# A change to a kernel

A Trainium2 kernel in raw Bass. Each change is traced through the code before it is run; then its result is given, and at the end why.

## The inputs

From the reference program:

~~~python
kernel_name = 'mk_flamingo_gated_d1_seqx_r2_6b4097'
~~~

The reference program's inputs, by name, type and shape:

~~~text
x: float32 [16, 224, 512]
ctx_768: float32 [16, 750, 384]
mask_BxS2_bk0: bool [16, 750]
g_xattn: float32 [1]
g_ffn: float32 [1]
L0_xattn_W_q: float32 [512, 512]
L0_xattn_W_k: float32 [384, 512]
L0_xattn_W_v: float32 [384, 512]
L0_xattn_W_o: float32 [512, 512]
L0_xattn_b_o: float32 [512]
L0_ffn_w1: float32 [2048, 512]
L0_ffn_b1: float32 [2048]
L0_ffn_w2: float32 [512, 2048]
L0_ffn_b2: float32 [512]
~~~

## The kernel

This version passes the check below. Parts that the changes do not touch are left out, as marked.

~~~python
from contextlib import ExitStack
import concourse.bass as bass
from concourse import mybir
from concourse.alu_op_type import AluOpType as ALU
ACT = mybir.ActivationFunctionType
AX = mybir.AxisListType
F32 = mybir.dt.float32
F16 = mybir.dt.float16
BF16 = mybir.dt.bfloat16
U8 = mybir.dt.uint8
NB = 16
TQ = 224
HT = TQ // 2
D = 512
KD = D // 128
J = 750
CH = J // 2
NT = 6
KT = J // NT
CD = 384
KC = CD // 128
H = 8
DH = 64
NP = H // 2
NU = 2 * H
F = 2048
KF = F // 128
NF = F // 512
PROBS = 4
WCH = 1024
NW = D * F // 128 // WCH
STAGES = 3
WS = 64.0
QSCALE = -(DH ** -0.5) / WS
BIG = 1e30
MAGIC = 12582912.0
QMAX = 127.0
EPS = 1e-5
CLIP = 1e-5
STAGE = {}
for _k in ("LC", "LX", "N1", "XN"):
    STAGE[_k] = 2
for _k in ("LM", "CX", "XT", "Q", "QL", "V", "K", "KL", "MB"):
    STAGE[_k] = 1
for _k in ("S", "E", "R", "T", "PV", "PL", "LR", "XB"):
    STAGE[_k] = 0
for _k in ("O", "L2", "L3", "L4", "XQ", "F1", "GE", "GS", "GM", "G2", "GI", "G3", "HT", "F2"):
    STAGE[_k] = -1
STAGE["PW"] = "projection weights"
STAGE["WA"] = "weight sums"
STAGE["WG"] = STAGE["WM"] = STAGE["WQ"] = "weight rounding"
STAGE_OF_ITEM = {("S", 0): 1, ("S", 1): 1, ("E", 0): 1, ("E", 1): 1, ("R", 0): 1, ("PV", NP - 1): -1,
                 ("PL", NP - 1): -1}
def stage(kind, n):
    return STAGE_OF_ITEM.get((kind, n), STAGE[kind])
SLOTS = [
    [("S", 2), ("R", 1), ("PV", 3), ("T", 0), ("LM", 0), ("PL", 3), ("XT", 0), ("E", 2), ("XT", 1), ("CX", 0),
     ("CX", 1)],
    [("S", 3), ("R", 2), ("T", 1), ("CX", 2), ("O", 0), ("Q", 0), ("LX", 0), ("PW", 0), ("E", 3), ("QL", 0),
     ("L2", 0)],
    [("S", 4), ("R", 3), ("T", 2), ("O", 1), ("LC", 0), ("L3", 0), ("E", 4), ("K", 0), ("L4", 0), ("KL", 0),
     ("PW", 1)],
    [("S", 5), ("R", 4), ("T", 3), ("K", 1), ("V", 0), ("E", 5), ("KL", 1), ("L2", 1)],
    [("S", 6), ("R", 5), ("XQ", 0), ("PV", 0), ("T", 4), ("F1", 0), ("E", 6), ("PL", 0), ("F1", 1), ("L3", 1),
     ("LR", 0)],
    [("S", 7), ("R", 6), ("T", 5), ("F1", 2), ("F1", 3), ("E", 7), ("GE", 0), ("L4", 1), ("V", 1), ("N1", 0)],
    [("S", 8), ("R", 7), ("T", 6), ("K", 2), ("XQ", 1), ("E", 8), ("KL", 2), ("GM", 0), ("Q", 1), ("QL", 1),
     ("XN", 0), ("PW", 2), ("PW", 3)],
    [("S", 9), ("R", 8), ("T", 7), ("V", 2), ("GS", 0), ("E", 9), ("K", 3), ("KL", 3), ("G2", 0)],
    [("S", 10), ("R", 9), ("PV", 1), ("T", 8), ("GI", 0), ("V", 3), ("E", 10), ("PL", 1)],
    [("S", 11), ("R", 10), ("T", 9), ("G3", 0), ("K", 4), ("F1", 4), ("E", 11), ("KL", 4), ("F1", 5),
     ("XB", 0)],
    [("S", 12), ("R", 11), ("T", 10), ("HT", 0), ("HT", 1), ("F1", 6), ("F1", 7), ("E", 12), ("GE", 1),
     ("V", 4), ("XB", 1)],
    [("S", 13), ("R", 12), ("T", 11), ("V", 5), ("GM", 1), ("E", 13), ("Q", 2), ("QL", 2)],
    [("S", 14), ("R", 13), ("PV", 2), ("T", 12), ("GS", 1), ("K", 5), ("E", 14), ("KL", 5), ("PL", 2),
     ("G2", 1)],
    [("S", 15), ("R", 14), ("T", 13), ("MB", 0), ("GI", 1), ("F2", 0), ("E", 15)],
    [("S", 0), ("R", 15), ("T", 14), ("G3", 1), ("K", 6), ("E", 0), ("Q", 3), ("KL", 6), ("QL", 3)],
    [("S", 1), ("R", 0), ("T", 15), ("HT", 2), ("HT", 3), ("K", 7), ("KL", 7), ("E", 1), ("F2", 1)],
]
ITEMS = []
for _n, _slot in enumerate(SLOTS):
    ITEMS += _slot + [("WA", _n)]
    ITEMS += [("WG", 0)] if _n == 0 else [("WM", 0)] if _n == 1 else [("WQ", _n - 2)] if _n < 14 else \
        [("WQ", 2 * _n - 16), ("WQ", 2 * _n - 15)]
TAIL = [
    ("PV", 3), ("PL", 3), ("O", 0), ("L2", 0), ("O", 1), ("L3", 0), ("L4", 0), ("XQ", 0), ("F1", 0), ("F1", 1),
    ("F1", 2), ("F1", 3), ("GE", 0), ("L2", 1), ("L3", 1), ("L4", 1), ("GM", 0), ("GS", 0), ("XQ", 1),
    ("F1", 4), ("F1", 5), ("G2", 0), ("GI", 0), ("F1", 6), ("F1", 7), ("GE", 1), ("G3", 0), ("HT", 0),
    ("HT", 1), ("GM", 1), ("GS", 1), ("G2", 1), ("GI", 1), ("G3", 1), ("F2", 0), ("HT", 2), ("HT", 3),
    ("F2", 1),
]
GROUPS = [item for item in ITEMS if item[0] in ("O", "XT", "V", "XQ", "F1", "PV", "Q", "K", "HT", "F2")]
RING = 4
BANK = {item: n % RING for n, item in enumerate(GROUPS)}
PER_BATCH = {
    "scores": NU, "turned": 2 * NU, "weighted": NP, "k_proj": 2 * NP, "v_proj": NT, "x_turned": 2,
    "q_proj": NP, "o_proj": 2, "xq_turned": 2, "hidden": 2 * NF, "h_turned": 4, "ffn_out": 2,
    "row_min": NU, "recips": NU, "pt_even": NU, "k_lo": 2 * NP, "q_lo": NP, "xt_lo": 2, "attn_lo": NP,
    "x_stats": 2, "x_mean": 2, "x_norm": 2, "x2": 2, "x2_stats": 2, "x2_mean": 2, "x2_cent": 2, "x2_max": 2,
    "x2_amp": 2, "x2_scale": 2, "x2_rec": 2, "x2_mult": 2, "x2_int": 2, "xq": 2, "xq_t": 2, "h_lin": 2 * NF,
# ... lines 103 to 107 left out
}
def last_user(group, items, before):
    for g in reversed(items[:items.index(group)]):
        if BANK.get(g) == BANK[group]:
            return g, 0
    for g in reversed(before):
        if BANK.get(g) == BANK[group]:
            return g, -1
    return None, 0
READ_BY = {
    "O": lambda n: ("x2", n), "XT": lambda n: ("xt_lo", n), "V": lambda n: ("v_out", n),
    "XQ": lambda n: ("xq_t", n), "F1": lambda n: ("h_lin", n), "PV": lambda n: ("attn_lo", n),
    "Q": lambda n: ("q_lo", n), "K": lambda n: ("k_lo", n),
    "HT": lambda n: (("ht_even", "ht_odd")[n % 2], n // 2), "F2": lambda n: ("y", n),
}
FULL = (2, 1, 0, -1)
def items_of(i):
    once = {-2: "projection weights", -1: "weight sums", 0: "weight rounding"}
    return TAIL if i == NB else [item for item in ITEMS if stage(*item) == once.get(i) or
                                 stage(*item) in FULL and 0 <= i + stage(*item) < NB]
STEADY = [item for item in ITEMS if stage(*item) in FULL]
LOOP_FROM, LOOP_TO = 2, NB - 2
def build(nc, x_d, ctx_d, mask_d, gx_d, gf_d, wq_d, wk_d, wv_d, wo_d, bo_d, w1_d, b1_d, w2_d, b2_d, out_d):
    with ExitStack() as stack:
        def sb(name, shape, dt):
            return stack.enter_context(nc.sbuf_tensor(name, shape, dt))
        def psum(name, shape, dt):
            return stack.enter_context(nc.psum_tensor(name, shape, dt))
        def sem(name):
            return stack.enter_context(nc.semaphore("s_" + name))
# ... lines 138 to 142 left out
        ones = sb("ones", [128, 128], F32)
        half_neg = sb("half_neg", [128, 2], F32)
        wq = sb("wq", [128, 2, KD, D], F16)
        wk = sb("wk", [128, 2, KC, D], F16)
        wv = sb("wv", [128, 2, KC, D], F16)
        wo = sb("wo", [128, 2, KD, D], F16)
        w1 = sb("w1", [128, KD * F], BF16)
        w2 = sb("w2", [128, KF * D], BF16)
        w1v = w1[:, :].rearrange("p (k f) -> p k f", k=KD)
        w2v = w2[:, :].rearrange("p (k n) -> p k n", k=KF)
        b1 = sb("b1", [HT, F], F32)
        gbo = sb("gbo", [HT, D], F32)
        gb2 = sb("gb2", [HT, D], F32)
        gate = sb("gate", [HT, 2], F32)
        tgate = sb("tgate", [HT, 2], F32)
        gx_ws = sb("gx_ws", [HT, 1], F32)
# ... lines 159 to 161 left out
        wthr = sb("wthr", [128, 4], F32)
# ... lines 163 to 192 left out
        h_sb = sb("h_sb", [128, F], F32)
        hq = sb("hq", [128, F], BF16)
        hqt = sb("hqt", [128, KF, HT], BF16)
# ... lines 196 to 199 left out
        tail_xqt = xt[:, :, :, :].rearrange("p a k q -> p (a k q)").bitcast(BF16)[:, 0:KD * HT]\
            .rearrange("p (k q) -> p k q", q=HT)
        def ffn_buffers(i, half):
            if i_is(i, NB) and half == 1:
                return tail_h, tail_hq, tail_hqt, tail_xqt
            return h_sb, hq, hqt, xqt
        s = {name: sem(name) for name in PER_BATCH}
        d_ctx, d_mask, d_x = sem("d_ctx"), sem("d_mask"), sem("d_x")
        d_k = [sem(f"d_k{n}") for n in range(NP)]
        d_q = [sem(f"d_q{n}") for n in range(NP)]
        d_res = [sem(f"d_res{n}") for n in range(2)]
        d_out = [sem(f"d_out{n}") for n in range(2)]
        d_w = [sem(f"d_w{n}") for n in range(4)]
        d_bias = sem("d_bias")
        d_chunk = [sem(f"d_chunk{n}") for n in range(STAGES)]
        passed = sem("passed")
        consts = sem("consts")
        zeroed = sem("zeroed")
        whi = sem("whi")
        wready = sem("wready")
        gates = sem("gates")
        gscale = sem("gscale")
        gbias = sem("gbias")
        w_abs = sem("w_abs")
        w_sum = sem("w_sum")
        w_total = sem("w_total")
        w_mean = sem("w_mean")
        w_thr = sem("w_thr")
        w_neg = sem("w_neg")
        w_quant = sem("w_quant")
        def count(name, b, n):
            return b * PER_BATCH[name] + (n + 1)
        def need(eng, name, b, n):
            value = count(name, b, n)
            if not isinstance(value, int) or value > 0:
                eng.wait_ge(s[name], value)
        def need_dma(eng, sm, times, b, parity=None):
            value = (b + 1) * (16 * times) if parity is None else (b - parity) * (8 * times) + 16 * times
            if not isinstance(value, int) or value > 0:
                eng.wait_ge(sm, value)
        def settle(eng):
            eng.sem_inc(passed, 1)
        def need_bank(pe, item, i, items, before):
            last, back = last_user(item, items, before)
            if last is not None:
                name, n = READ_BY[last[0]](last[1])
                need(pe, name, i + back + stage(*last), n)
        def bodies(eng, emit):
            for i in range(-2, LOOP_FROM):
                emit(i, i % 2, items_of(i), items_of(i - 1))
            with eng.Fori(LOOP_FROM // 2, LOOP_TO // 2) as twice:
                emit(twice * 2, 0, STEADY, STEADY)
                emit(twice * 2 + 1, 1, STEADY, STEADY)
            for i in range(LOOP_TO, NB + 1):
                emit(i, i % 2, items_of(i), items_of(i - 1))
        stage_q = h_sb[:, :].rearrange("p (k n) -> p k n", k=KD)
        stage_k = xr[:, :, :, :].rearrange("p a b n -> p (a b) n")[:, 0:KC, :]
        stage_v = v_sb[:, 1, 0:KC, :]
        stage_o = pt[:, :, :, :].rearrange("p a t q -> p (a t q)")[:, 0:KD * D].rearrange("p (k n) -> p k n", k=KD)
        SPLITS = [(wq, stage_q, wq_d), (wk, stage_k, wk_d), (wv, stage_v, wv_d), (wo, stage_o, wo_d)]
        USES_W = {"Q": 1, "K": 2, "V": 3, "O": 4}
        def chunk_stage(n):
            if n % STAGES < 2:
                return h_sb[:, (n % STAGES) * WCH:(n % STAGES + 1) * WCH]
            return xr[:, 1, :, :].rearrange("p a n -> p (a n)")
        def chunk_of(w_1, w_2, n):
            return (w_1, w_2)[n // NW][:, (n % NW) * WCH:(n % NW + 1) * WCH]
        block = stack.enter_context(nc.Block())
        @block.sync
        def _(sp):
            def emit(i, par, items, before):
                for kind, n in items:
                    if kind == "PW":
                        _, staged, dram = SPLITS[n]
                        sp.dma_start(staged, dram[:, :, :]).then_inc(d_w[n], 16)
                        continue
                    if kind in ("WA", "WQ"):
                        first = 0 if n == 0 and kind == "WA" else n + STAGES - 1
                        for m in range(first, n + STAGES):
                            if kind == "WA" and m == 0:
                                sp.wait_ge(wready, 2)
                            if kind == "WA" and m >= 2 * NW:
                                sp.wait_ge(w_abs, m - STAGES + 1)
                                sp.dma_start(chunk_stage(m), chunk_of(w1_d, w2_d, m - 2 * NW))\
                                    .then_inc(d_chunk[m % STAGES], 16)
                            elif kind == "WA":
                                if m >= STAGES:
                                    sp.wait_ge(w_abs, m - STAGES + 1)
                                sp.dma_start(chunk_stage(m), chunk_of(w1_d, w2_d, m))\
                                    .then_inc(d_chunk[m % STAGES], 16)
                            elif m < 2 * NW:
                                if m == STAGES - 1:
                                    sp.wait_ge(w_abs, 2 * NW)
                                else:
                                    sp.wait_ge(w_quant, m - STAGES + 1)
                                sp.dma_start(chunk_stage(m + 2 * NW), chunk_of(w1_d, w2_d, m))\
                                    .then_inc(d_chunk[(m + 2 * NW) % STAGES], 16)
                        continue
                    if kind in ("WM", "WG"):
                        continue
                    b = i + stage(kind, n)
                    p = (par + stage(kind, n)) % 2
                    if kind == "LC":
                        need(sp, "ctx_lo", b - 1, KC - 1)
                        settle(sp)
# ... lines 305 to 309 left out
                    elif kind == "LM":
                        need(sp, "mask_bias", b - 1, 0)
                        settle(sp)
                        sp.dma_start(mask[:, :], mask_d[b, :].partition_broadcast(HT)).then_inc(d_mask, 16)
                    elif kind == "LR":
                        if i_is(i, 1):
                            sp.wait_ge(w_quant, 2 * NW)
                        need_dma(sp, d_out[p], 2, b - 2, p)
                        settle(sp)
# ... lines 319 to 328 left out
                    elif kind == "KL" and n % 2 == 1:
# ... lines 330 to 334 left out
                        for e in range(2):
                            for part in range(2):
                                sp.dma_start(k_st[part * DH:(part + 1) * DH, 2 * j + e, :],
                                             k_nat[e * DH:(e + 1) * DH, part, :]).then_inc(d_k[j], 16)
                    elif kind == "F2":
                        need(sp, "y", b, n)
                        settle(sp)
                        sp.dma_start(out_d[b, :, n, :], xr[0:HT, p, n, :]).then_inc(d_out[p], 16)
                if i_is(i, -2):
                    sp.dma_start(gate[:, 0:1], gx_d[:].partition_broadcast(HT)).then_inc(d_bias, 16)
                    sp.dma_start(gate[:, 1:2], gf_d[:].partition_broadcast(HT)).then_inc(d_bias, 16)
                    sp.dma_start(gbo[:, :], bo_d[:].partition_broadcast(HT)).then_inc(d_bias, 16)
                    sp.dma_start(gb2[:, :], b2_d[:].partition_broadcast(HT)).then_inc(d_bias, 16)
                    sp.dma_start(b1[:, :], b1_d[:].partition_broadcast(HT)).then_inc(d_bias, 16)
            bodies(sp, emit)
            for p in range(2):
                sp.wait_ge(d_out[p], 32 * (NB // 2))
        @block.tensor
        def _(pe):
            pe.wait_ge(consts, 6)
            def split_product(out, terms, tiles):
                steps = [(t, a, c) for t in range(tiles) for a, c in ((0, 0), (1, 0), (0, 1))]
                for m, (t, a, c) in enumerate(steps):
                    lhs, rhs = terms(a, c, t)
                    mm = nc.tensor.matmul(out, lhs, rhs, start=(m == 0), stop=(m == len(steps) - 1))
                return mm
            def emit(i, par, items, before):
                for kind, n in items:
                    if kind == "WM":
                        pe.wait_ge(w_sum, 1)
                        need(pe, "pt_even", 0, 1)
                        nc.tensor.matmul(ps_t[:, 0, 0:2], ones[:, :], wsum[:, :], start=True,
                                         stop=True).then_inc(w_total, 1)
                        continue
                    if kind in ("PW", "WA", "WG", "WQ"):
                        continue
                    b = i + stage(kind, n)
                    p = (par + stage(kind, n)) % 2
                    g = ps_g[BANK[kind, n]] if (kind, n) in BANK else None
                    if n == 0 and kind in USES_W and i_is(b, 0):
                        pe.wait_ge(wready, USES_W[kind])
                    if g is not None:
                        need_bank(pe, (kind, n), i, items, before)
# ... lines 378 to 386 left out
                                                      q_st[:, h, part, half * HT:(half + 1) * HT],
                                                      k_st[:, h, c * CH:(c + 1) * CH],
                                                      start=(part == 0), stop=(part == 1))
                        mm.then_inc(s["scores"], 1)
                    elif kind == "T":
                        need(pe, "probs", b, n)
                        if n == 2 and i_is(i, 0):
                            pe.wait_ge(w_mean, 1)
                        for c in range(2):
                            need(pe, ("pt_even", "pt_odd")[c], b, n - 1)
                            for t in range(NT // 2):
                                key = (c * (NT // 2) + t) * KT
                                mm = nc.tensor.transpose(ps_t[0:KT, c, t * HT:(t + 1) * HT],
# ... lines 400 to 418 left out
                    elif kind == "Q":
                        need(pe, "xt_lo", b, 1)
                        split_product(g[:, 0:TQ], lambda a, c, k: (wq[:, a, k, n * 128:(n + 1) * 128],
                                                                   xt[:, c, k, :]), KD).then_inc(s["q_proj"], 1)
                    elif kind == "K":
                        need(pe, "ctx_lo", b, KC - 1)
# ... lines 425 to 443 left out
                    elif kind == "F1":
# ... lines 445 to 447 left out
                        if n == 0 and i_is(i, 1):
                            pe.wait_ge(w_quant, 2 * NW)
                        for k in range(KD):
                            mm = nc.tensor.matmul(g[0:HT, :], xqt_h[:, k, :], w1v[:, k, f * 512:(f + 1) * 512],
# ... lines 452 to 473 left out
        def _(dve):
            dve.memset(half_neg[:, :], -0.5).then_inc(consts, 1)
            def emit(i, par, items, before):
                for kind, n in items:
                    if kind == "PW":
                        w, staged, _ = SPLITS[n]
                        dve.wait_ge(whi, n + 1)
                        nc.vector.scalar_tensor_tensor(out=w[:, 1, :, :], in0=staged, scalar=WS, in1=w[:, 0, :, :],
                                                       op0=ALU.mult, op1=ALU.subtract).then_inc(wready, 1)
                        continue
                    if kind == "WG":
# ... lines 485 to 492 left out
                    if kind == "WM":
                        dve.wait_ge(w_abs, 2 * NW)
                        nc.vector.tensor_reduce(wsum[:, :], wabs[:, :].rearrange("p (a c) -> p a c", a=2), AX.X,
                                                ALU.add).then_inc(w_sum, 1)
# ... lines 497 to 499 left out
                        dve.wait_ge(w_mean, 1)
                        nc.vector.tensor_scalar(wthr[:, 0:2], wmean[:, :], 0.5, None, ALU.mult).then_inc(w_thr, 1)
                        nc.vector.tensor_scalar(wthr[:, 2:4], wmean[:, :], -0.5, None, ALU.mult).then_inc(w_thr, 1)
                        nc.vector.tensor_tensor(gw2[:, :], wmean[0:HT, 1:2], tgate[:, 1:2], ALU.mult)\
                            .then_inc(w_thr, 1)
                        continue
                    if kind == "WQ":
                        m = n // NW
                        at = n + 2 * NW
                        dve.wait_ge(d_chunk[at % STAGES], 16 * (at // STAGES + 1))
                        dve.wait_ge(w_thr, 3)
                        if n >= 2:
                            dve.wait_ge(w_quant, n - 1)
                        below = hq[:, (n % 2) * WCH:(n % 2 + 1) * WCH]
                        nc.vector.tensor_scalar(below, chunk_stage(at), wthr[:, 2 + m:3 + m], None,
                                                ALU.is_lt).then_inc(w_neg, 1)
                        dve.wait_ge(w_neg, n + 1)
                        nc.vector.scalar_tensor_tensor(out=chunk_of(w1, w2, n), in0=chunk_stage(at),
                                                       scalar=wthr[:, m:m + 1], in1=below, op0=ALU.is_gt,
                                                       op1=ALU.subtract).then_inc(w_quant, 1)
                        continue
                    if kind == "WA":
                        continue
                    b = i + stage(kind, n)
                    p = (par + stage(kind, n)) % 2
                    g = ps_g[BANK[kind[0] + {"QL": "", "KL": "", "PL": "V"}[kind], n]] \
                        if kind in ("QL", "KL", "PL") else ps_g[BANK[kind, n]] if (kind, n) in BANK else None
                    if kind == "S":
                        need(dve, "scores", b, n)
# ... lines 529 to 538 left out
                    elif kind == "T":
# ... lines 540 to 542 left out
                        nc.vector.tensor_copy(pt[0:KT, h % 2, 0:NT // 2, half * HT:(half + 1) * HT],
                                              ps_t[0:KT, 0, 0:NT // 2 * HT].rearrange("p (t q) -> p t q", q=HT))\
                            .then_inc(s["pt_even"], 1)
                    elif kind == "PL":
                        need(dve, "attn_hi", b, n)
                        nc.vector.tensor_tensor(attn[:, 1, n, :], g[:, 0:TQ], attn[:, 0, n, :], ALU.subtract)\
                            .then_inc(s["attn_lo"], 1)
                    elif kind == "KL":
                        need(dve, "k_hi", b, n)
                        c = n % 2
                        nc.vector.scalar_tensor_tensor(out=k_nat[:, 1, c * CH:(c + 1) * CH], in0=g[:, 0:CH],
                                                       scalar=1.0 / WS, in1=k_nat[:, 0, c * CH:(c + 1) * CH],
                                                       op0=ALU.mult, op1=ALU.subtract).then_inc(s["k_lo"], 1)
                    elif kind == "QL":
                        need(dve, "q_hi", b, n)
# ... lines 558 to 590 left out
                    elif kind == "L2":
# ... lines 592 to 601 left out
                        nc.vector.tensor_reduce(sm2[:, n, 2:3], xc[:, n, :], AX.X, ALU.max,
                                                apply_absolute_value=True).then_inc(s["x2_max"], 1)
                    elif kind == "L3":
                        need(dve, "x2_rstd", b, n)
# ... lines 606 to 609 left out
                        nc.vector.tensor_scalar(sm2[:, n, 4:5], sm2[:, n, 3:4], 1.0 / QMAX, wmean[0:HT, 0:1],
                                                ALU.mult, ALU.mult).then_inc(s["x2_scale"], 1)
                        nc.vector.reciprocal(sm2[:, n, 5:6], sm2[:, n, 3:4]).then_inc(s["x2_rec"], 1)
                        need(dve, "x2_rec", b, n)
                        nc.vector.tensor_scalar(sm2[:, n, 6:7], sm2[:, n, 5:6], sm2[:, n, 1:2], QMAX, ALU.mult,
                                                ALU.mult).then_inc(s["x2_mult"], 1)
                    elif kind == "L4":
                        need(dve, "x2_mult", b, n)
# ... lines 618 to 629 left out
                    elif kind == "F1":
# ... lines 631 to 636 left out
                        nc.vector.scalar_tensor_tensor(out=h_h[0:HT, f * 512:(f + 1) * 512], in0=g[0:HT, :],
                                                       scalar=sm2[:, half, 4:5], in1=b1[:, f * 512:(f + 1) * 512],
                                                       op0=ALU.mult, op1=ALU.add).then_inc(s["h_lin"], 1)
                    elif kind == "GM":
                        need(dve, "gelu", b, n)
                        h_h, _, _, _ = ffn_buffers(i, n)
                        nc.vector.tensor_reduce(smh[:, n, 2:3], h_h[0:HT, :], AX.X, ALU.max,
                                                apply_absolute_value=True).then_inc(s["h_max"], 1)
                    elif kind == "G2":
                        need(dve, "h_rms", b, n)
# ... lines 647 to 650 left out
                        nc.vector.tensor_scalar(smh[:, n, 4:5], smh[:, n, 3:4], 1.0 / QMAX, gw2[:, 0:1],
                                                ALU.mult, ALU.mult).then_inc(s["h_scale"], 1)
                        nc.vector.reciprocal(smh[:, n, 5:6], smh[:, n, 3:4]).then_inc(s["h_rec"], 1)
                        need(dve, "h_rec", b, n)
                        nc.vector.tensor_scalar(smh[:, n, 6:7], smh[:, n, 5:6], smh[:, n, 1:2], QMAX, ALU.mult,
                                                ALU.mult).then_inc(s["h_mult"], 1)
                    elif kind == "G3":
                        need(dve, "h_int", b, n)
                        need(dve, "h_sq", b, n)
                        h_h, hq_h, _, _ = ffn_buffers(i, n)
                        nc.vector.tensor_scalar(hq_h[0:HT, :], h_h[0:HT, :], MAGIC, None, ALU.subtract)\
                            .then_inc(s["hq"], 1)
                    elif kind == "HT" and n % 2 == 0:
                        need(dve, "h_turned", b, n)
# ... lines 665 to 678 left out
        def _(act):
            def emit(i, par, items, before):
                for kind, n in items:
                    if kind == "PW":
                        w, staged, _ = SPLITS[n]
                        act.wait_ge(d_w[n], 16)
                        nc.scalar.activation(w[:, 0, :, :], staged, ACT.Copy, scale=WS).then_inc(whi, 1)
                        continue
                    if kind == "WG":
                        act.wait_ge(d_bias, 80)
                        nc.scalar.activation(tgate[:, :], gate[:, :], ACT.Tanh).then_inc(gates, 1)
                        continue
                    if kind == "WA":
                        act.wait_ge(d_chunk[n % STAGES], 16 * (n // STAGES + 1))
                        if n >= 2:
                            act.wait_ge(w_abs, n - 1)
                        nc.scalar.activation(hq[:, (n % 2) * WCH:(n % 2 + 1) * WCH], chunk_stage(n), ACT.Abs,
                                             accum_out=wabs[:, n:n + 1]).then_inc(w_abs, 1)
                        continue
                    if kind in ("WQ", "WM"):
                        continue
                    b = i + stage(kind, n)
                    p = (par + stage(kind, n)) % 2
                    g = ps_g[BANK[kind, n]] if (kind, n) in BANK else None
                    if kind == "E":
                        need(act, "row_min", b, n)
# ... lines 705 to 772 left out
        def _(pool):
            nc.gpsimd.memset(ones[:, :], 1.0).then_inc(consts, 1)
            for m in (ident, ident_h):
                nc.gpsimd.memset(m[:, :], 0.0).then_inc(consts, 1)
            pool.wait_ge(consts, 4)
            for m in (ident, ident_h):
                nc.gpsimd.affine_select(out=m[:, :], in_=m[:, :], compare_op=ALU.not_equal, fill=1.0, base=0,
                                        pattern=[[-1, 128]], channel_multiplier=1).then_inc(consts, 1)
            def emit(i, par, items, before):
                for kind, n in items:
                    if kind in ("PW", "WA", "WG", "WM", "WQ"):
                        continue
                    b = i + stage(kind, n)
                    p = (par + stage(kind, n)) % 2
                    if kind == "R":
                        need(pool, "recips", b, n)
                        settle(pool)
                        nc.gpsimd.tensor_scalar(prob[:, n % PROBS, :], prob[:, n % PROBS, :], rrec[:, n:n + 1], 1.0,
                                                ALU.mult, ALU.mult).then_inc(s["probs"], 1)
                    elif kind == "CX":
                        need(pool, "ctx_hi", b, n)
# ... lines 794 to 810 left out
                    elif kind == "XB":
                        if n == 0:
                            need_dma(pool, d_res[p], 1, b, p)
                            if i_is(i, 0):
                                pool.wait_ge(gbias, 2)
                        nc.gpsimd.tensor_tensor(xr[0:HT, p, n, :], xr[0:HT, p, n, :], gbo[:, :], ALU.add)\
                            .then_inc(s["x_res"], 1)
# ... lines 818 to 843 left out
            bodies(pool, emit)
def i_is(i, value):
    return isinstance(i, int) and i == value
def kernel(**inputs):
    import numpy as np
    import concourse.bacc as bacc
    from concourse.bass_utils import run_bass_kernel_spmd
    def rows(w, tiles):
        w = np.asarray(w)
        return np.ascontiguousarray(w.reshape(tiles, 128, w.shape[1]).transpose(1, 0, 2))
# ... lines 854 to 872 left out
    args = [nc.dram_tensor(f"in_{k}", a.shape, mybir.dt.from_np(a.dtype), kind="ExternalInput").ap()
            for k, a in arrays.items()]
    out = nc.dram_tensor("out", (NB, HT, 2, D), F32, kind="ExternalOutput").ap()
# ... lines 876 to 880 left out
~~~

## The check

Each version is built for the chip and then run in the instruction-level simulator with its race detector on. The run must end, and the outputs must be finite and agree with the reference within bounds. A version can fail by a data race, a semaphore race, a deadlock, NaN or inf, wrong values, a read of memory that it has not written, or a refusal by the build. The simulator fills memory that was never written with NaN and refuses most reads of bytes that still belong to an earlier tile.

## Change 1, to the kernel above

~~~diff
--- before.py
+++ after.py
@@ -46,9 +46,6 @@
     STAGE[_k] = 0
 for _k in ("O", "L2", "L3", "L4", "XQ", "F1", "GE", "GS", "GM", "G2", "GI", "G3", "HT", "F2"):
     STAGE[_k] = -1
-STAGE["PW"] = "projection weights"
-STAGE["WA"] = "weight sums"
-STAGE["WG"] = STAGE["WM"] = STAGE["WQ"] = "weight rounding"
 STAGE_OF_ITEM = {("S", 0): 1, ("S", 1): 1, ("E", 0): 1, ("E", 1): 1, ("R", 0): 1, ("PV", NP - 1): -1,
                  ("PL", NP - 1): -1}
 def stage(kind, n):
@@ -56,16 +53,14 @@
 SLOTS = [
     [("S", 2), ("R", 1), ("PV", 3), ("T", 0), ("LM", 0), ("PL", 3), ("XT", 0), ("E", 2), ("XT", 1), ("CX", 0),
      ("CX", 1)],
-    [("S", 3), ("R", 2), ("T", 1), ("CX", 2), ("O", 0), ("Q", 0), ("LX", 0), ("PW", 0), ("E", 3), ("QL", 0),
-     ("L2", 0)],
-    [("S", 4), ("R", 3), ("T", 2), ("O", 1), ("LC", 0), ("L3", 0), ("E", 4), ("K", 0), ("L4", 0), ("KL", 0),
-     ("PW", 1)],
+    [("S", 3), ("R", 2), ("T", 1), ("CX", 2), ("O", 0), ("Q", 0), ("LX", 0), ("E", 3), ("QL", 0), ("L2", 0)],
+    [("S", 4), ("R", 3), ("T", 2), ("O", 1), ("LC", 0), ("L3", 0), ("E", 4), ("K", 0), ("L4", 0), ("KL", 0)],
     [("S", 5), ("R", 4), ("T", 3), ("K", 1), ("V", 0), ("E", 5), ("KL", 1), ("L2", 1)],
     [("S", 6), ("R", 5), ("XQ", 0), ("PV", 0), ("T", 4), ("F1", 0), ("E", 6), ("PL", 0), ("F1", 1), ("L3", 1),
      ("LR", 0)],
     [("S", 7), ("R", 6), ("T", 5), ("F1", 2), ("F1", 3), ("E", 7), ("GE", 0), ("L4", 1), ("V", 1), ("N1", 0)],
-    [("S", 8), ("R", 7), ("T", 6), ("K", 2), ("XQ", 1), ("E", 8), ("KL", 2), ("GM", 0), ("Q", 1), ("QL", 1),
-     ("XN", 0), ("PW", 2), ("PW", 3)],
+    [("S", 8), ("R", 7), ("T", 6), ("K", 2), ("XQ", 1), ("XN", 0), ("E", 8), ("KL", 2), ("GM", 0), ("Q", 1),
+     ("QL", 1)],
     [("S", 9), ("R", 8), ("T", 7), ("V", 2), ("GS", 0), ("E", 9), ("K", 3), ("KL", 3), ("G2", 0)],
     [("S", 10), ("R", 9), ("PV", 1), ("T", 8), ("GI", 0), ("V", 3), ("E", 10), ("PL", 1)],
     [("S", 11), ("R", 10), ("T", 9), ("G3", 0), ("K", 4), ("F1", 4), ("E", 11), ("KL", 4), ("F1", 5),
@@ -79,11 +74,17 @@
     [("S", 0), ("R", 15), ("T", 14), ("G3", 1), ("K", 6), ("E", 0), ("Q", 3), ("KL", 6), ("QL", 3)],
     [("S", 1), ("R", 0), ("T", 15), ("HT", 2), ("HT", 3), ("K", 7), ("KL", 7), ("E", 1), ("F2", 1)],
 ]
-ITEMS = []
-for _n, _slot in enumerate(SLOTS):
-    ITEMS += _slot + [("WA", _n)]
-    ITEMS += [("WG", 0)] if _n == 0 else [("WM", 0)] if _n == 1 else [("WQ", _n - 2)] if _n < 14 else \
-        [("WQ", 2 * _n - 16), ("WQ", 2 * _n - 15)]
+ONCE = {
+    -2: {1: [("PD", 0)], 2: [("PD", 1)], 3: [("PD", 2)], 6: [("PW", 0), ("PW", 1)]},
+    -1: {0: [("PD", 3)], 2: [("PW", 2)], 5: [("PW", 3)], 8: [("BD", 0)]},
+    0: {2: [("WG", 0)], 3: [("WM", 0)]},
+}
+for _n in range(2 * NW):
+    ONCE[-1 if _n < 13 else 0].setdefault((_n + 3) % 16, []).insert(0, ("WA", _n))
+    ONCE[0].setdefault(4 + _n * 3 // 4, []).append(("WQ", _n))
+def in_order(wanted, once):
+    return [item for n, slot in enumerate(SLOTS) for item in [x for x in slot if wanted(x)] + once.get(n, [])]
+STEADY = in_order(lambda item: True, {})
 TAIL = [
     ("PV", 3), ("PL", 3), ("O", 0), ("L2", 0), ("O", 1), ("L3", 0), ("L4", 0), ("XQ", 0), ("F1", 0), ("F1", 1),
     ("F1", 2), ("F1", 3), ("GE", 0), ("L2", 1), ("L3", 1), ("L4", 1), ("GM", 0), ("GS", 0), ("XQ", 1),
@@ -91,7 +92,7 @@
     ("HT", 1), ("GM", 1), ("GS", 1), ("G2", 1), ("GI", 1), ("G3", 1), ("F2", 0), ("HT", 2), ("HT", 3),
     ("F2", 1),
 ]
-GROUPS = [item for item in ITEMS if item[0] in ("O", "XT", "V", "XQ", "F1", "PV", "Q", "K", "HT", "F2")]
+GROUPS = [item for item in STEADY if item[0] in ("O", "XT", "V", "XQ", "F1", "PV", "Q", "K", "HT", "F2")]
 RING = 4
 BANK = {item: n % RING for n, item in enumerate(GROUPS)}
 PER_BATCH = {
@@ -120,12 +121,8 @@
     "Q": lambda n: ("q_lo", n), "K": lambda n: ("k_lo", n),
     "HT": lambda n: (("ht_even", "ht_odd")[n % 2], n // 2), "F2": lambda n: ("y", n),
 }
-FULL = (2, 1, 0, -1)
 def items_of(i):
-    once = {-2: "projection weights", -1: "weight sums", 0: "weight rounding"}
-    return TAIL if i == NB else [item for item in ITEMS if stage(*item) == once.get(i) or
-                                 stage(*item) in FULL and 0 <= i + stage(*item) < NB]
-STEADY = [item for item in ITEMS if stage(*item) in FULL]
+    return TAIL if i == NB else in_order(lambda item: 0 <= i + stage(*item) < NB, ONCE.get(i, {}))
 LOOP_FROM, LOOP_TO = 2, NB - 2
 def build(nc, x_d, ctx_d, mask_d, gx_d, gf_d, wq_d, wk_d, wv_d, wo_d, bo_d, w1_d, b1_d, w2_d, b2_d, out_d):
     with ExitStack() as stack:
@@ -146,10 +143,11 @@
         wk = sb("wk", [128, 2, KC, D], F16)
         wv = sb("wv", [128, 2, KC, D], F16)
         wo = sb("wo", [128, 2, KD, D], F16)
-        w1 = sb("w1", [128, KD * F], BF16)
-        w2 = sb("w2", [128, KF * D], BF16)
-        w1v = w1[:, :].rearrange("p (k f) -> p k f", k=KD)
-        w2v = w2[:, :].rearrange("p (k n) -> p k n", k=KF)
+        w12 = sb("w12", [128, KD * F + KF * D], BF16)
+        w1, w2 = w12[:, 0:KD * F], w12[:, KD * F:KD * F + KF * D]
+        w1_full = w12[:, :].bitcast(F32)
+        w1v = w1.rearrange("p (k f) -> p k f", k=KD)
+        w2v = w2.rearrange("p (k n) -> p k n", k=KF)
         b1 = sb("b1", [HT, F], F32)
         gbo = sb("gbo", [HT, D], F32)
         gb2 = sb("gb2", [HT, D], F32)
@@ -211,6 +209,7 @@
         d_out = [sem(f"d_out{n}") for n in range(2)]
         d_w = [sem(f"d_w{n}") for n in range(4)]
         d_bias = sem("d_bias")
+        d_full = [sem(f"d_full{n}") for n in range(NW)]
         d_chunk = [sem(f"d_chunk{n}") for n in range(STAGES)]
         passed = sem("passed")
         consts = sem("consts")
@@ -226,6 +225,7 @@
         w_mean = sem("w_mean")
         w_thr = sem("w_thr")
         w_neg = sem("w_neg")
+        w_first = sem("w_first")
         w_quant = sem("w_quant")
         def count(name, b, n):
             return b * PER_BATCH[name] + (n + 1)
@@ -258,44 +258,55 @@
         stage_o = pt[:, :, :, :].rearrange("p a t q -> p (a t q)")[:, 0:KD * D].rearrange("p (k n) -> p k n", k=KD)
         SPLITS = [(wq, stage_q, wq_d), (wk, stage_k, wk_d), (wv, stage_v, wv_d), (wo, stage_o, wo_d)]
         USES_W = {"Q": 1, "K": 2, "V": 3, "O": 4}
-        def chunk_stage(n):
-            if n % STAGES < 2:
-                return h_sb[:, (n % STAGES) * WCH:(n % STAGES + 1) * WCH]
+        def ring(m):
+            if m % STAGES < 2:
+                return h_sb[:, (m % STAGES) * WCH:(m % STAGES + 1) * WCH]
             return xr[:, 1, :, :].rearrange("p a n -> p (a n)")
-        def chunk_of(w_1, w_2, n):
-            return (w_1, w_2)[n // NW][:, (n % NW) * WCH:(n % NW + 1) * WCH]
+        def columns(w, n):
+            return w[:, (n % NW) * WCH:(n % NW + 1) * WCH]
+        def float_chunk(eng, n, again):
+            if n < NW:
+                if eng is not None:
+                    eng.wait_ge(d_full[n], 16)
+                return columns(w1_full, n)
+            m = n - NW + NW * again
+            if eng is not None:
+                eng.wait_ge(d_chunk[m % STAGES], 16 * (m // STAGES + 1))
+            return ring(m)
         block = stack.enter_context(nc.Block())
         @block.sync
         def _(sp):
             def emit(i, par, items, before):
                 for kind, n in items:
-                    if kind == "PW":
+                    if kind == "PD":
                         _, staged, dram = SPLITS[n]
                         sp.dma_start(staged, dram[:, :, :]).then_inc(d_w[n], 16)
                         continue
+                    if kind == "BD":
+                        sp.dma_start(gate[:, 0:1], gx_d[:].partition_broadcast(HT)).then_inc(d_bias, 16)
+                        sp.dma_start(gate[:, 1:2], gf_d[:].partition_broadcast(HT)).then_inc(d_bias, 16)
+                        sp.dma_start(gbo[:, :], bo_d[:].partition_broadcast(HT)).then_inc(d_bias, 16)
+                        sp.dma_start(gb2[:, :], b2_d[:].partition_broadcast(HT)).then_inc(d_bias, 16)
+                        sp.dma_start(b1[:, :], b1_d[:].partition_broadcast(HT)).then_inc(d_bias, 16)
+                        continue
                     if kind in ("WA", "WQ"):
-                        first = 0 if n == 0 and kind == "WA" else n + STAGES - 1
-                        for m in range(first, n + STAGES):
-                            if kind == "WA" and m == 0:
+                        load = n + 2 if kind == "WA" else NW + n + 2
+                        if kind == "WQ" and not NW <= n < 2 * NW - 2:
+                            continue
+                        for m in range(0 if kind == "WA" and n == 0 else load, load + 1):
+                            if m < NW:
+                                sp.dma_start(columns(w1_full, m), columns(w1_d, m)).then_inc(d_full[m], 16)
+                                continue
+                            at = m - NW
+                            if at < STAGES:
                                 sp.wait_ge(wready, 2)
-                            if kind == "WA" and m >= 2 * NW:
+                            elif at - STAGES < NW:
                                 sp.wait_ge(w_abs, m - STAGES + 1)
-                                sp.dma_start(chunk_stage(m), chunk_of(w1_d, w2_d, m - 2 * NW))\
-                                    .then_inc(d_chunk[m % STAGES], 16)
-                            elif kind == "WA":
-                                if m >= STAGES:
-                                    sp.wait_ge(w_abs, m - STAGES + 1)
-                                sp.dma_start(chunk_stage(m), chunk_of(w1_d, w2_d, m))\
-                                    .then_inc(d_chunk[m % STAGES], 16)
-                            elif m < 2 * NW:
-                                if m == STAGES - 1:
-                                    sp.wait_ge(w_abs, 2 * NW)
-                                else:
-                                    sp.wait_ge(w_quant, m - STAGES + 1)
-                                sp.dma_start(chunk_stage(m + 2 * NW), chunk_of(w1_d, w2_d, m))\
-                                    .then_inc(d_chunk[(m + 2 * NW) % STAGES], 16)
-                        continue
-                    if kind in ("WM", "WG"):
+                            else:
+                                sp.wait_ge(w_quant, at - STAGES + 1)
+                            sp.dma_start(ring(at), columns(w2_d, at)).then_inc(d_chunk[at % STAGES], 16)
+                        continue
+                    if kind in ("PW", "WM", "WG"):
                         continue
                     b = i + stage(kind, n)
                     p = (par + stage(kind, n)) % 2
@@ -340,12 +351,6 @@
                         need(sp, "y", b, n)
                         settle(sp)
                         sp.dma_start(out_d[b, :, n, :], xr[0:HT, p, n, :]).then_inc(d_out[p], 16)
-                if i_is(i, -2):
-                    sp.dma_start(gate[:, 0:1], gx_d[:].partition_broadcast(HT)).then_inc(d_bias, 16)
-                    sp.dma_start(gate[:, 1:2], gf_d[:].partition_broadcast(HT)).then_inc(d_bias, 16)
-                    sp.dma_start(gbo[:, :], bo_d[:].partition_broadcast(HT)).then_inc(d_bias, 16)
-                    sp.dma_start(gb2[:, :], b2_d[:].partition_broadcast(HT)).then_inc(d_bias, 16)
-                    sp.dma_start(b1[:, :], b1_d[:].partition_broadcast(HT)).then_inc(d_bias, 16)
             bodies(sp, emit)
             for p in range(2):
                 sp.wait_ge(d_out[p], 32 * (NB // 2))
@@ -362,11 +367,11 @@
                 for kind, n in items:
                     if kind == "WM":
                         pe.wait_ge(w_sum, 1)
-                        need(pe, "pt_even", 0, 1)
+                        need(pe, "pt_even", 0, 3)
                         nc.tensor.matmul(ps_t[:, 0, 0:2], ones[:, :], wsum[:, :], start=True,
                                          stop=True).then_inc(w_total, 1)
                         continue
-                    if kind in ("PW", "WA", "WG", "WQ"):
+                    if kind in ("PD", "BD", "PW", "WA", "WG", "WQ"):
                         continue
                     b = i + stage(kind, n)
                     p = (par + stage(kind, n)) % 2
@@ -390,7 +395,7 @@
                         mm.then_inc(s["scores"], 1)
                     elif kind == "T":
                         need(pe, "probs", b, n)
-                        if n == 2 and i_is(i, 0):
+                        if n == 4 and i_is(i, 0):
                             pe.wait_ge(w_mean, 1)
                         for c in range(2):
                             need(pe, ("pt_even", "pt_odd")[c], b, n - 1)
@@ -505,20 +510,21 @@
                         continue
                     if kind == "WQ":
                         m = n // NW
-                        at = n + 2 * NW
-                        dve.wait_ge(d_chunk[at % STAGES], 16 * (at // STAGES + 1))
-                        dve.wait_ge(w_thr, 3)
-                        if n >= 2:
-                            dve.wait_ge(w_quant, n - 1)
                         below = hq[:, (n % 2) * WCH:(n % 2 + 1) * WCH]
-                        nc.vector.tensor_scalar(below, chunk_stage(at), wthr[:, 2 + m:3 + m], None,
-                                                ALU.is_lt).then_inc(w_neg, 1)
+                        place = hqt[:, :, :].rearrange("p k q -> p (k q)")[:, 0:WCH] if n == 0 \
+                            else columns((w1, w2)[m], n)
                         dve.wait_ge(w_neg, n + 1)
-                        nc.vector.scalar_tensor_tensor(out=chunk_of(w1, w2, n), in0=chunk_stage(at),
-                                                       scalar=wthr[:, m:m + 1], in1=below, op0=ALU.is_gt,
-                                                       op1=ALU.subtract).then_inc(w_quant, 1)
-                        continue
-                    if kind == "WA":
+                        rounded = nc.vector.scalar_tensor_tensor(out=place, in0=float_chunk(dve, n, True),
+                                                                 scalar=wthr[:, m:m + 1], in1=below,
+                                                                 op0=ALU.is_gt, op1=ALU.subtract)
+                        if n == 0:
+                            rounded.then_inc(w_first, 1)
+                            dve.wait_ge(w_first, 1)
+                            nc.vector.tensor_copy(columns(w1, 0), place).then_inc(w_quant, 1)
+                        else:
+                            rounded.then_inc(w_quant, 1)
+                        continue
+                    if kind in ("PD", "BD", "WA"):
                         continue
                     b = i + stage(kind, n)
                     p = (par + stage(kind, n)) % 2
@@ -689,13 +695,13 @@
                         nc.scalar.activation(tgate[:, :], gate[:, :], ACT.Tanh).then_inc(gates, 1)
                         continue
                     if kind == "WA":
-                        act.wait_ge(d_chunk[n % STAGES], 16 * (n // STAGES + 1))
+                        chunk = float_chunk(act, n, False)
                         if n >= 2:
                             act.wait_ge(w_abs, n - 1)
-                        nc.scalar.activation(hq[:, (n % 2) * WCH:(n % 2 + 1) * WCH], chunk_stage(n), ACT.Abs,
+                        nc.scalar.activation(hq[:, (n % 2) * WCH:(n % 2 + 1) * WCH], chunk, ACT.Abs,
                                              accum_out=wabs[:, n:n + 1]).then_inc(w_abs, 1)
                         continue
-                    if kind in ("WQ", "WM"):
+                    if kind in ("PD", "BD", "WQ", "WM"):
                         continue
                     b = i + stage(kind, n)
                     p = (par + stage(kind, n)) % 2
@@ -780,7 +786,18 @@
                                         pattern=[[-1, 128]], channel_multiplier=1).then_inc(consts, 1)
             def emit(i, par, items, before):
                 for kind, n in items:
-                    if kind in ("PW", "WA", "WG", "WM", "WQ"):
+                    if kind == "WQ":
+                        chunk = float_chunk(pool, n, True)
+                        pool.wait_ge(w_thr, 3)
+                        pool.wait_ge(w_abs, 2 * NW)
+                        if n >= 2:
+                            pool.wait_ge(w_quant, n - 1)
+                        m = n // NW
+                        nc.gpsimd.tensor_scalar(hq[:, (n % 2) * WCH:(n % 2 + 1) * WCH], chunk,
+                                                wthr[:, 2 + m:3 + m], 1.0, ALU.is_lt, ALU.mult)\
+                            .then_inc(w_neg, 1)
+                        continue
+                    if kind in ("PD", "BD", "PW", "WA", "WG", "WM"):
                         continue
                     b = i + stage(kind, n)
                     p = (par + stage(kind, n)) % 2
~~~

### Trace

1. Hunks in order.
- The string stages go. PW leaves SLOTS and XN 0 moves ahead of E 8 in slot 6. ONCE places PD, PW, BD, WA, WG, WM and WQ; GROUPS comes from STEADY.
- `w12` replaces `w1` and `w2`, with fp32 view `w1_full`. `d_full` (8) and `w_first` are new.
- `ring`, `columns` and `float_chunk` replace the chunk helpers. The sync queue gets PD, BD and new load rules.
- On PE, WM needs `pt_even` (0, 3) and T 4 waits on `w_mean`. On DVE, WQ loses its compare and gains `place`. On ACT, WA reads `float_chunk`. On Pool, WQ does the compare into `hq`.

2. Sizes. NW = 512·2048/128/1024 = 8. `w12` has 8192 + 8192 bf16 columns, 32768 bytes per partition, as the two old tensors had. `w1_full` has 8192 fp32 columns: chunk n is bytes 4096n to 4096n+4095. Nothing grows, and nine semaphores are added. The whole semaphore count cannot be formed from the printed lines.

3. Placement. WA n goes to slot (n+3)%16: n = 0..12 in slots 3..15 of i = -1, n = 13..15 in slots 0..2 of i = 0. WQ n goes to slot 4 + 3n//4 of i = 0: 4, 4, 5, 6, 7, 7, 8, 9, 10, 10, 11, 12, 13, 13, 14, 15. `insert(0, ...)` gives slot 2 of i = 0 as WA 15, WG; slot 3 is WM. Every once-item is therefore emitted in numeric order, before i = 1. Does each engine handle each new kind? Sync handles PD, BD, WA and WQ and skips PW, WM and WG. PE handles WM and skips six kinds. DVE handles PW, WG, WM and WQ and skips PD, BD and WA. ACT handles PW, WG and WA and skips PD, BD, WQ and WM. Pool handles WQ and skips the rest. None reaches `stage(kind, n)` with a missing key.

4. Loads. WA 0 loads m = 0, 1, 2 and WA n loads m = n+2, up to 17. WQ 8..13 load 18..23. All of 0..23 appear once: 8 for w1, then `at` = 0..15 for w2, twice over via `n % NW`.
- `at` 0..2 (WA 6..8) wait `wready` 2. PW 0 and PW 1 read `h_sb` and `xr` at i = -2, so the staging bytes are free.
- `at` 3 (m = 11) waits `w_abs` 9, the read of ring item 0 by WA 8. `at` 10 (m = 18) waits `w_abs` 16, the read of item 7 by WA 15.
- `at` 11 waits `w_quant` 9, the rounding of item 8 by WQ 8; `at` 15 waits 13, that of item 12.
Pool's read of the same item precedes `w_quant`, because DVE waits `w_neg` n+1.

5. Are the counts on `d_chunk` exact? Second-pass item n (8..15) waits `16 * (n // 3 + 1)` on `d_chunk[n % 3]`. Item 8 needs 48 after items 2, 5 and 8. Each slot has one load in flight, since the next load waits for the reader. Each `d_full` carries a single DMA. The Trainium skill's DMA page asks for the full 16 and one semaphore per in-flight slot; both hold.

6. Do roundings overwrite floats still wanted? Rounded chunk n is bytes 2048n to 2048n+2047, inside float chunk n//2 for n < 8. Chunks 8..15 start at byte 16384, so they land in float chunks 4..7.
- n = 0 would overwrite its own input, but `place` is `hqt` (1792 columns, 1024 used). `dve.wait_ge(w_first, 1)` orders the same-engine read-after-write before the copy to bytes 0..2047. Pool's read of chunk 0 ended at `w_neg` 1.
- n = 1 writes bytes 2048..4095, in chunk 0, whose last reader was WQ 0.
- n = 2 writes into chunk 1, last read by WQ 1 on Pool (`w_neg` 2) and by WQ 1 on DVE. In its WQ branch Pool 2 waits `w_quant` only for 1, which does not cover WQ 1 on DVE. It is a write after a read on the same engine; in slot 5 Pool also waits `recips` for R 6, which DVE issues after WQ 1, and its `w_neg` 3 carries that to DVE. No stale read arises.
- n = 7 writes into chunk 3; n = 8 into chunk 4, read at WQ 4; n = 15 into chunk 7, read at WQ 7.
ACT's reads of all floats precede `w_abs` 16, which Pool waits for.

7. The `hq` halves. ACT writes WA 14 and WA 15 there; Pool waits `w_abs` 16 before WQ 0. Pool n ≥ 2 waits `w_quant` n-1, the DVE read of n-2. For Pool 2 that is `w_quant` 1, given by the copy, after the stt 0 read. Pool 15 waits 14. DVE reads `below` after `w_neg` n+1.

8. Does DVE need its dropped waits? `w_thr` 3 is now waited by Pool, whose `w_neg` DVE awaits, so it carries over. The chunk wait is emitted by `float_chunk(dve, n, True)` before the instruction. The Pool operands are SBUF only: fp32 chunk, [128, 1] fp32 threshold, immediate 1.0, bf16 output of 0 or 1. `is_lt` times 1.0 gives the old value. The Trainium skill does not say that Pool refuses a compare in this form.

9. Values: (x > t) - (x < -t) as before. WM sums `wabs` as 8 + 8 columns, and w1 fills columns 0..7.

10. PSUM for WM. `need(pe, "pt_even", 0, 3)` is a wait for 4, met by the DVE copy in T 3 of slot 3, ahead of WM in DVE order. PE's next writer of `ps_t` is T 4 in slot 4, held by `w_mean`. DVE reaches WM once WA 15 (slot 2) is done, so both meet. Lines 497 to 499 are left out.

11. Cycles? Sync at WA n waits for ACT's WA n-1; at WQ n (9..13) for DVE's WQ n-1; at WQ 8 for `w_abs` 16. Pool's WQ n waits for DVE's WQ n-2, and DVE's WQ n for Pool's WQ n. Every wait points to an earlier item, or to an earlier step of the same item.

12. Projection weights. PD 0..2 at i = -2 slots 1..3 precede PW 0, 1 (slot 6) and PW 2 (i = -1, slot 2); PD 3 (slot 0) precedes PW 3 (slot 5). Q 0 needs `wready` 1, K 0 needs 2, V 0 (slot 3) needs 3, after slot 2. Does the `pt` staging outlive its use? Batch 0's T copies come at i = 0, and ACT reaches E 0 only after DVE's `row_min`, behind PW 3. `v_sb[:, 1]` is first written for batch 1 at i = 0, after batch 0's V groups awaited `wready` 3.

13. BD at i = -1 slot 8 feeds WG at i = 0 slot 2; XB 0 waits `gbias` 2 in slot 9. Batch 0's F1 comes at i = 1, where PE waits `w_quant` 16, and `LR` there does too, covering `xr[:, 1]`, `h_sb` and `hqt`. `LR` at i = 0 writes `xr[:, 0]`, freed by `wready` 2.

14. XN now precedes E 8. N 1 is in slot 5, and XT comes a batch-step later in slot 0. The XN bodies are left out; nothing printed ties XN to E 8, KL 2, GM 0 or Q 1. BANK is unchanged, as XN holds no bank.

15. Weighing. No fault was found. The riskiest new access is the rounding in place over live float chunks; it is closed by the `hqt` detour with `dve.wait_ge(w_first, 1)` for chunk 0 and, against Pool's reads, by `dve.wait_ge(w_neg, n + 1)` for the others. What remains is the Pool compare and the unseen XN bodies. The forecast is a pass.

Verdict before the run: it passes the check (chance of passing: 83 in 100).

### Result

The version passed the check.

## Why change 1 passed

A near version read memory that it had not written, or went out of bounds:

~~~text
RuntimeError: Attempt to read data for sbuf tensor tgate (id: 19) accessed memory that's uninitialized
~~~

From that version to this one:

~~~diff
--- before.py
+++ after.py
@@ -77,6 +77,6 @@
 ONCE = {
     -2: {1: [("PD", 0)], 2: [("PD", 1)], 3: [("PD", 2)], 6: [("PW", 0), ("PW", 1)]},
-    -1: {0: [("PD", 3)], 2: [("PW", 2)], 5: [("PW", 3)], 10: [("BD", 0)]},
-    0: {3: [("WM", 0)], 6: [("WG", 0)]},
+    -1: {0: [("PD", 3)], 2: [("PW", 2)], 5: [("PW", 3)], 8: [("BD", 0)]},
+    0: {2: [("WG", 0)], 3: [("WM", 0)]},
 }
 for _n in range(2 * NW):
@@ -292,5 +292,5 @@
                     if kind in ("WA", "WQ"):
                         load = n + 2 if kind == "WA" else NW + n + 2
-                        if kind == "WQ" and not 0 <= n < 2 * NW - 2:
+                        if kind == "WQ" and not NW <= n < 2 * NW - 2:
                             continue
                         for m in range(0 if kind == "WA" and n == 0 else load, load + 1):
~~~

The place most easily broken is `tgate`. On DVE, WM runs `nc.vector.tensor_tensor(gw2[:, :], wmean[0:HT, 1:2], tgate[:, 1:2], ALU.mult)`, and the only printed writer is ACT's `nc.scalar.activation(tgate[:, :], gate[:, :], ACT.Tanh)` in WG, which waits `d_bias` 80, the five DMAs of BD.

The near version had `0: {3: [("WM", 0)], 6: [("WG", 0)]}`. DVE reached WM, and its read of `tgate`, before its own WG item, and WM's printed waits (`w_abs`, `w_mean`) do not name `gates`. The message names exactly that buffer as uninitialized.

This version has `0: {2: [("WG", 0)], 3: [("WM", 0)]}`, so DVE passes its WG item before WM, as in the starting kernel (slots 0 and 1); ACT skips WM and has only WG. The diff also changes two other things. BD moves from slot 10 to slot 8. The sync guard `0 <= n` becomes `NW <= n`, which stops WQ 0..7 from loading m = 10..17 a second time. The message does not report that second fault. Emission order alone does not order ACT's write before DVE's read: `w_abs` 16 is raised by WA 15, which stands before WG on ACT. The wait that carries it is likely on `gates` in DVE's WG branch, whose body is left out.

The rounding over live floats also holds. Chunk 0 goes through `hqt`, and later roundings land only in float chunks already read. The deciding rule, that bytes need a writer ordered before their first read, comes from the message.

On a chip. No chip run of this version is shown, and a pass in the simulator leaves that open.

The trace in hindsight. The forecast was right. Steps 4 to 7 decided it: loads 0..23 once each, ring waits of 9, 16, 9 and 13, and rounding that trails the reads all recount correctly.

The trace missed `tgate`. Step 13 takes BD to WG, and step 10 takes WM's `pt_even` and `w_mean`, but neither asks whether WG precedes WM's read of `tgate`, the fault the near version's message reports.

Steps 10, 13 and 14 touch left-out lines (the origin of `w_mean`, the `LR` and XN bodies). The pass settles in the simulator step 8's doubt over Pool's `is_lt` with a multiply, and step 14's over XN.

To carry over. When one-time setup items are moved between slots of a schedule, check for each buffer that the item writing it still precedes the item reading it, and that a semaphore wait, not emission order alone, joins the two engines.
